# A change to a kernel

A Trainium2 kernel in raw Bass. Each change is traced through the code before it is run; then its result is given, and at the end why.

## The inputs

From the reference program:

~~~python
kernel_name = 'mk_flamingo_gated_d4_seqx_r4_ddd3a8'
~~~

The reference program's inputs, by name, type and shape:

~~~text
x: float32 [4, 512, 256]
ctx_512: float32 [4, 64, 128]
g_xattn: float32 [4]
g_ffn: float32 [4]
L0_xattn_Wk: float32 [256, 256]
L0_xattn_bk: float32 [256]
L0_xattn_Wq: float32 [256, 256]
L0_xattn_bq: float32 [256]
L0_xattn_Wv: float32 [256, 256]
L0_xattn_bv: float32 [256]
L0_xattn_Wck: float32 [128, 256]
L0_xattn_bck: float32 [256]
L0_xattn_Wcq: float32 [256, 256]
L0_xattn_bcq: float32 [256]
L0_xattn_Wcv: float32 [128, 256]
L0_xattn_bcv: float32 [256]
L0_xattn_Wp: float32 [256, 256]
L0_xattn_bp: float32 [256]
L0_ffn_W_fc: float32 [1024, 256]
L0_ffn_b_fc: float32 [1024]
L0_ffn_A_fc: float32 [16, 256]
L0_ffn_B_fc: float32 [1024, 16]
L0_ffn_W_proj: float32 [256, 1024]
L0_ffn_b_proj: float32 [256]
L0_ffn_A_proj: float32 [16, 1024]
L0_ffn_B_proj: float32 [256, 16]
L1_xattn_Wq: float32 [256, 256]
L1_xattn_Wkv: float32 [512, 128]
L1_xattn_Wo: float32 [256, 256]
L1_ffn_W_in: float32 [256, 1024]
L1_ffn_b_in: float32 [1024]
L1_ffn_W_out: float32 [1024, 256]
L1_ffn_b_out: float32 [256]
L2_xattn_Wq: float32 [256, 256]
L2_xattn_bq: float32 [256]
L2_xattn_Wk: float32 [128, 256]
L2_xattn_bk: float32 [256]
L2_xattn_Wv: float32 [128, 256]
L2_xattn_bv: float32 [256]
L2_ffn_w_g: float32 [256, 8]
L2_ffn_c_fc: float32 [8, 256, 1024]
L2_ffn_c_proj: float32 [8, 1024, 256]
L3_xattn_ln1_g: float32 [256]
L3_xattn_ln1_b: float32 [256]
L3_xattn_ln2_g: float32 [256]
L3_xattn_ln2_b: float32 [256]
L3_xattn_a1_wq: float32 [16, 256, 32]
L3_xattn_a1_wk: float32 [16, 256, 32]
L3_xattn_a1_wv: float32 [16, 256, 32]
L3_xattn_a1_li1_w: float32 [512, 256]
L3_xattn_a1_li1_b: float32 [256]
L3_xattn_a1_lnx_g: float32 [256]
L3_xattn_a1_lnx_b: float32 [256]
L3_xattn_a1_lny_g: float32 [256]
L3_xattn_a1_lny_b: float32 [256]
L3_xattn_a1_ln3_g: float32 [256]
L3_xattn_a1_ln3_b: float32 [256]
L3_xattn_a1_li2_w: float32 [256, 1024]
L3_xattn_a1_li2_b: float32 [1024]
L3_xattn_a1_li3_w: float32 [1024, 256]
L3_xattn_a1_li3_b: float32 [256]
L3_xattn_a2_wq: float32 [16, 256, 32]
L3_xattn_a2_wk: float32 [16, 128, 32]
L3_xattn_a2_wv: float32 [16, 128, 32]
L3_xattn_a2_li1_w: float32 [512, 256]
L3_xattn_a2_li1_b: float32 [256]
L3_xattn_a2_lnx_g: float32 [256]
L3_xattn_a2_lnx_b: float32 [256]
L3_xattn_a2_lny_g: float32 [128]
L3_xattn_a2_lny_b: float32 [128]
L3_xattn_a2_ln3_g: float32 [256]
L3_xattn_a2_ln3_b: float32 [256]
L3_xattn_a2_li2_w: float32 [256, 1024]
L3_xattn_a2_li2_b: float32 [1024]
L3_xattn_a2_li3_w: float32 [1024, 256]
L3_xattn_a2_li3_b: float32 [256]
L3_ffn_gate_w: float32 [16, 256]
L3_ffn_gate_bias: float32 [16]
L3_ffn_gate_proj: float32 [16, 352, 256]
L3_ffn_up_proj: float32 [16, 352, 256]
L3_ffn_down_proj: float32 [16, 256, 352]
L3_ffn_shared_gate_w: float32 [704, 256]
L3_ffn_shared_up_w: float32 [704, 256]
L3_ffn_shared_down_w: float32 [256, 704]
~~~

## The kernel

This version passes the check below. Parts that the changes do not touch are left out, as marked.

~~~python
import concourse.bass as bass
from concourse import mybir
from contextlib import ExitStack
F32 = mybir.dt.float32
U32 = mybir.dt.uint32
BF16 = mybir.dt.bfloat16
ALU = mybir.AluOpType
ACT = mybir.ActivationFunctionType
AX, AXY = mybir.AxisListType.X, mybir.AxisListType.XY
RMAX = bass.bass_isa.ReduceOp.max
P = 128
B, T, C = 4, 512, 256
QT = T // P
NT = B * QT
KC = C // P
TC, CC = 64, 128
H = 16
FF = 4 * C
FC = FF // P
D0, D3 = 16, 32
SLOT = 32
# ... lines 22 to 25 left out
E3, I3 = 16, 352
# ... lines 27 to 44 left out
ROWS = ["b0v", "b0cv", "b0p", "b0proj", "b1out", "b2v", "ln1g", "ln1b", "ln2g", "ln2b",
# ... lines 46 to 56 left out
def program(nc, x_in, ctxT_in, ctx_in, gates_in, packs_in, lora_in, rows_in, e2_in, e3_in,
            slots2, yslots2, slots3, yslots3, out):
    ctx = ExitStack()
    with ctx:
        def sems(stage, names):
            return dict(**{n: ctx.enter_context(nc.semaphore(f"{stage}_{n}")) for n in names.split()})
# ... lines 63 to 69 stand in the diff
                   ("kv", 10368), ("wa", width("w0a") + width("w0f") + width("w1a")), ("wf", 2 * 2048 + FC)]
# ... lines 71 to 85 left out
        def region(name, off=0, n=None):
            a, size = LAY[name]
            n = size - off if n is None else n
            assert off + n <= at - a
            return arena[:, a + off:a + off + n]
        def view(name, pattern, start=0, cols=None, **k):
            return region(name, start, cols).rearrange(pattern, **k)
        PS = ctx.enter_context(nc.psum_tensor("PS", [P, 8, 512], F32))
        X = view("X", "p (t c) -> p t c", c=C)
        XN = view("V", "p (t c) -> p t c", 0, NT * C, c=C)
        XNT = view("V", "p (k n) -> p k n", 0, KC * NT * P, k=KC)
        ident = region("ident")
        ones = region("ones")
        small = region("small")
        tg = region("tgate")
        xn = view("xn", "p (t c) -> p t c", c=C)
        xT = view("xT", "p (k n) -> p k n", k=KC)
# ... lines 103 to 105 left out
        qT = view("qT", "p (k n) -> p k n", n=T)
        kT = view("kT", "p (k n) -> p k n", n=T)
# ... lines 108 to 111 left out
        row = {n: region("rows", i * C, C) for i, n in enumerate(ROWS)}
        gbias = region("rows", len(ROWS) * C, E3)
        def pack_views(names, start, name):
            off = start
# ... lines 116 to 127 left out
        W.update(pack_views(["w3a", "w3b", "w3g"], W3_OFF, "kv"))
# ... lines 129 to 140 stand in the diff
        assert LAY["kv"][0] + o3 <= at, (LAY["kv"][0] + o3, at)
# ... lines 142 to 145 left out
        def scratch(n):
            so[0] += n
            assert so[0] <= LAY["small"][1], so[0]
            return small[:, so[0] - n:so[0]]
# ... lines 150 to 154 left out
        rsum = scratch(64)
        rrec = scratch(64)
# ... lines 157 to 162 stand in the diff
        cround = scratch(1)
        wcomb = scratch(NT * NX3)
# ... lines 165 to 167 left out
        ld = sems("ld", "zeroed x ctx small w0a w0f w1a w1f w2a w3a w3b w3g stored ctx3")
        cst = sems("const", "step ready masks shifted packed")
        norm = sems("norm", "var rstd")
# ... lines 171 to 184 left out
            def link(self, ins):
                self.wait(self.mark(ins))
# ... lines 187 to 195 left out
        def dve_norm(ch, it, src, dst, n=QT, first=0):
# ... lines 197 to 208 left out
        def pool_norm(pool, it, n=QT):
            pool.wait_ge(norm["var"], it + 1)
            nc.gpsimd.tensor_tensor(rstd[:, 0:n], varp[:, 0:n], mhalf[:, 0:n], ALU.pow).then_inc(norm["rstd"], 1)
# ... lines 212 to 225 left out
        def pe_context(pe, s, kv, wk, wv, kT_src, vdup, ready):
            ready()
            for c in range(kv["nch"]):
                nc.tensor.matmul(PS[:, c, 0:B * TC], wk[:, c * P:(c + 1) * P], kT_src,
# ... lines 230 to 269 stand in the diff
        def widths(t, causal):
            return (list(range(t + 1)), (t + 1) * P) if causal else (list(range(t, QT)), T)
# ... lines 272 to 292 left out
        def sums_of(cfg, c):
            n = QT * 4 * per_chunk(cfg)
            return slice(c * n, (c + 1) * n)
# ... lines 296 to 415 left out
        def act_self(act, s, it, j, cfg):
# ... lines 417 to 434 left out
            def turn(n, first, count):
                t = STEPS[n][1]
                mine = [x for x in at_step[n][0] if x[1] == "a"]
                for r, _, kt in mine[first:first + count]:
                    act.wait_ge(s["pT_psum"], tally(cfg, it, "pT_psum", r + 1))
                    to, of = turn_copy(cfg, r, kt, t)
                    nc.scalar.activation(to, of, ACT.Copy).then_inc(s["pT_act"], 1)
            for n in range(len(STEPS) + 1):
                for half in range(2):
# ... lines 444 to 446 left out
                    if n >= 1:
                        turn(n - 1, half, 1)
                if n >= 1 and at_step[n - 1][1] is not None:
# ... lines 450 to 456 stand in the diff
            for i, (what, c) in enumerate(todo):
# ... lines 458 to 461 left out
            def top(n, hh):
                w = widths(STEPS[n][1], cfg["causal"])[1]
                m = n * 4 + hh
                v.wait_ge(s["scores"], tally(cfg, it, "scores", m + 1))
# ... lines 466 to 474 left out
                        ins = nc.vector.tensor_tensor(to, of, region("later").unsqueeze(1).to_broadcast([P, 4, P]),
                                                      ALU.mult)
# ... lines 477 to 479 left out
            for n in range(len(STEPS) + 1):
# ... lines 481 to 488 left out
                if n >= 1:
                    turn(n - 1, 1, 3)
                    out_ = at_step[n - 1][1]
                    if out_ is not None:
                        r, c = out_
# ... lines 494 to 530 stand in the diff
            for t in range(QT):
                pe.wait_ge(s["probs"], it * QT + t + 1)
                if t >= 1:
                    pe.wait_ge(s["pT"], (it * QT + t) * 2)
                for r in range(H // 2):
                    ins = nc.tensor.transpose(PS[:, 4 + r // 4, (r % 4) * P:(r % 4 + 1) * P],
                                              region("Pr", (t % 2) * 1024 + r * P, P), ident)
                    if r % 4 == 3:
# ... lines 539 to 558 stand in the diff
                nc.scalar.activation(pr, pr, ACT.Exp).then_inc(s["probs"], 1)
            exp(0)
            for t in range(QT):
                if t + 1 < QT:
# ... lines 563 to 586 stand in the diff
                ch.link(nc.vector.tensor_reduce(mx, sc, AX, ALU.max))
                nc.vector.tensor_tensor(
# ... lines 589 to 619 stand in the diff
                for c in range(nch):
                    ins = nc.tensor.matmul(PS[:, t // 2, (t % 2) * C:(t % 2 + 1) * C], qT[:, c, t * P:(t + 1) * P],
# ... lines 622 to 640 stand in the diff
                ch.link(nc.vector.scalar_tensor_tensor(out=xr, in0=bias.unsqueeze(1).to_broadcast([P, QT, C]), scalar=gate,
                                                       in1=xr, op0=ALU.mult, op1=ALU.add))
            for i in range(2):
                v.wait_ge(s["out_psum"], it * 2 + i + 1)
# ... lines 645 to 657 left out
                    ins = nc.tensor.matmul(PS[:, f % 4, :], cfg["w1"][:, k * FF + f * P:k * FF + (f + 1) * P], xT[:, k, :],
                                           start=k == 0, stop=k == KC - 1)
# ... lines 660 to 701 left out
        def scaled_copies(g, bb, g2=None, b2=None):
            def a():
                ins = nc.scalar.activation(xT[:, 0, :], PS[:, 6, :], ACT.Identity, bias=bb[:, 0:1], scale=g[:, 0:1])
                if g2 is not None:
                    ins = nc.scalar.activation(xT2[:, 0, :], PS[:, 6, :], ACT.Identity, bias=b2[:, 0:1],
                                               scale=g2[:, 0:1])
# ... lines 708 to 713 left out
                ins.then_inc(xf["xT_dve"], 1)
# ... lines 715 to 723 stand in the diff
            nc.tensor.matmul(PS[:, 3, 0:8], region("shift"), b0qk, start=True, stop=True).then_inc(cst["shifted"], 1)
        def dve_biases(v, ch):
            v.wait_ge(cst["shifted"], 1)
            ch.link(nc.vector.tensor_copy(bqm[:, 4:8], PS[:, 3, 1:8:2]))
            nc.vector.tensor_scalar(bqm[:, 0:4:2], w0["bq"][:, 0:4:2], D0 ** -0.5, None, ALU.mult)
            nc.vector.tensor_scalar(bqm[:, 1:4:2], bqm[:, 4:6], D0 ** -0.5, None, ALU.mult)
            nc.vector.tensor_tensor(bk0, w0["bk"][:, 0:4:2], bqm[:, 6:8], ALU.add).then_inc(cst["masks"], 1)
# ... lines 731 to 752 left out
        def value3(kt, h):
            return V3[:, kt, h * D3:(h + 1) * D3]
# ... lines 755 to 767 stand in the diff
        sq = sems("quant", "lora_psum folded amax all w1scale w1")
# ... lines 769 to 772 left out
        sd = sems("l1ffn", "win_psum win_act win_dve amax amax_all scale xq_act xq h_psum h hq_act hq out_psum "
# ... lines 774 to 934 left out
                        ins = nc.tensor.matmul(PS[:, 6 + c, :], w2["wq"][:, k * C + c * P:k * C + (c + 1) * P],
                                               xT[:, k, :], start=k == 0, stop=k == KC - 1)
# ... lines 937 to 967 left out
                nc.vector.tensor_scalar(k2T[:, c, :], PS[:, c, 0:B * TC], w2["bk"][:, c:c + 1], None, ALU.add
                                        ).then_inc(s["kv"], 1)
# ... lines 970 to 978 left out
                nc.vector.tensor_copy(v2b, v2[:, bass.ds(b, 1), :].rearrange("p b e -> p (b e)")).then_inc(s["vb"], 1)
# ... lines 980 to 983 left out
                    nc.vector.tensor_scalar(qT[:, c, :], PS[:, 6 + c, :], w2["bq"][:, c:c + 1], None, ALU.add
                                            ).then_inc(s["q"], 1)
# ... lines 986 to 1019 left out
        etile = region("Pr", 0, 4096)
# ... lines 1021 to 1078 left out
        def dve_rank(ch, val, rank, e, n=NT):
# ... lines 1080 to 1510 left out
            def batch(jj, i, last=False):
                j = jj * 3 + i
                pe.wait_ge(s[f"w{i}"], jj * 16 + 16)
                pe.wait_ge(s["xT"], j + 1)
                for c, n in enumerate(IC3):
                    pe.wait_ge(s["hidden"], j * 3 + (SH + c - 2))
                    for up in range(2):
                        for k in range(KC):
                            off = up * 2 * I3 + k * I3 + c * P
                            ins = nc.tensor.matmul(PS[0:n, 2 * c + up, 0:BN], wbuf3[i][:, off:off + n],
                                                   xsT3[i][:, k, :], start=k == 0, stop=k == KC - 1)
                        ins.then_inc((s["act_in"], s["dve_in"])[up], 1)
                if i < 2:
                    transposes(jj, i + 1)
                elif not last:
                    transposes(jj + 1, 0)
                pe.wait_ge(s["copied"], j + 3)
                for t in range(ST3):
                    for c, n in enumerate(IC3):
                        if t == 0:
                            pe.wait_ge(s["hidden"], j * 3 + (SH + c + 1))
                        ins = nc.tensor.matmul(PS[:, 7, t * C:(t + 1) * C], hid3[c][0:n, t * P:(t + 1) * P],
                                               wbuf3[i][0:n, 4 * I3 + c * C:4 * I3 + (c + 1) * C],
                                               start=c == 0, stop=c == len(IC3) - 1)
                ins.then_inc(s["o_psum"], 1)
# ... lines 1536 to 1552 left out
                nc.vector.tensor_copy(xsT3[i].rearrange("p k n -> p (k n)"), PS[:, 6, :]).then_inc(s["xT"], 1)
            def batch(jj, i, first=False, last=False):
                j = jj * 3 + i
                for c, n in enumerate(IC3):
                    v.wait_ge(s["dve_in"], j * 3 + (SH + c + 1))
                    v.wait_ge(s["extra"], j * 3 + (SH + c + 2))
                    nc.vector.tensor_tensor(hid3[c][0:n, :], gate3[c][0:n, :], PS[0:n, 2 * c + 1, 0:BN], ALU.mult
                                            ).then_inc(s["hidden"], 1)
                if not (last and i == 2):
                    rows_copy(j + 1, (i + 1) % 3)
                if not first:
                    v.wait_ge(s[f"y{i}_stored"], jj * 16)
                v.wait_ge(s["o_psum"], j + (SO + 1))
                nc.vector.tensor_copy(ys3[i], PS[:, 7, :]).then_inc(s["copied"], 1)
# ... lines 1567 to 1625 left out
        s3k = sems("kv3", "tok xT_psum xT kv_psum kv_ready")
        ca, cd = scaled_copies(w3["xg"], w3["xb"], w3["yg"], w3["yb"])
        c3s = dict(after=c0s, nq=4, nch=4, d=D3, causal=False, wq=w3["wq"], wk=w3["wk"], wv=w3["wv"], xq=xT, xkv=xT2,
                   evac=dict(q="d", k="a", v="d"), dve_q=q3_on_dve, act_k=k3_on_act, dve_v=v3_on_dve,
                   values=value3, shares=region("xT", 0, T), copy_x_act=ca, copy_x_dve=cd)
        c3o = dict(nch=4, wo=w3["li1"])
# ... lines 1632 to 1640 stand in the diff
        ctx3 = xT.rearrange("p k n -> p (k n)")[:, 0:B * 2 * TC]
        def pe_context3(pe):
            pe.wait_ge(ld["w3b"], 16)
            pe.wait_ge(s3k["tok"], 1)
            for b in range(B):
                ins = nc.tensor.transpose(PS[:, 0, b * P:(b + 1) * P], xn[:, b, 0:CC], ident)
            ins.then_inc(s3k["xT_psum"], 1)
            pe_context(pe, s3k, kv3, w3b["wk"], w3b["wv"], ctx3.rearrange("p (b j n) -> p b j n", b=B, j=2)[:, :, 0, :],
                       lambda b: ctx3[:, b * P:(b + 1) * P], lambda: pe.wait_ge(s3k["xT"], 1))
            pe.wait_ge(s3k["kv_ready"], kv_count(kv3))
        def dve_context3(v, base):
            ch = Chain(v, dve_step, base)
            v.wait_ge(ld["ctx3"], 16)
            dve_norm(ch, N_CTX, lambda t: ctok[:, t, :], lambda t: xn[:, t, 0:CC]).then_inc(s3k["tok"], 1)
            v.wait_ge(s3k["xT_psum"], 1)
# ... lines 1656 to 1662 stand in the diff
                ch.link(nc.vector.tensor_tensor(x1, x, r.unsqueeze(1).to_broadcast([P, QT, C]), op))
        def dve_add(v, s, it, bank0, terms, bias, ch):
# ... lines 1665 to 1667 left out
            for i in range(2):
                v.wait_ge(s["out_psum"], it * 2 + i + 1)
# ... lines 1670 to 1674 left out
        def dve_l3a(v, base):
            of = lambda z: (lambda t: z[:, t, :])
            def first_norms(b, ch):
# ... lines 1678 to 1680 left out
                dve_affine(ch, row["ln1g"], row["ln1b"])
# ... lines 1682 to 1688 stand in the diff
                dve_add(v, sf, b * 2 + B, 4, [xo, x1], row["a1li3b"], ch)
                ch.link(dve_norm(ch, nb + 3, of(xo), of(xn), first=2))
# ... lines 1691 to 1697 stand in the diff
                for term in (row["a2li3b"].unsqueeze(1).to_broadcast([P, QT, C]), x1):
# ... lines 1699 to 1712 left out
            ch = Chain(v, dve_step, ch.after(B - 1))
# ... lines 1714 to 1720 stand in the diff
            sp.dma_start(X, x_in.rearrange("(t p) c -> p t c", p=P)).then_inc(ld["x"], 16)
            sp.dma_start(region("ctx"), ctxT_in).then_inc(ld["ctx"], 16)
            sp.dma_start(region("rows"), rows_in.rearrange("a n -> (a n)").partition_broadcast(P)).then_inc(ld["small"], 16)
            sp.dma_start(region("gates"), gates_in.rearrange("a n -> (a n)").partition_broadcast(P)).then_inc(ld["small"], 16)
# ... lines 1725 to 1754 left out
        def _(pool):
            g = nc.gpsimd
            n = [0]
            def link(ins):
                n[0] += 1
                ins.then_inc(cst["step"], 1)
                pool.wait_ge(cst["step"], n[0])
# ... lines 1762 to 1770 left out
            g.memset(region("V"), 0.0)
# ... lines 1772 to 1785 stand in the diff
            g.tensor_copy(causal16[:, :], region("causal"))
# ... lines 1787 to 1790 left out
            for to, of in ((wq0, w0["wq"]), (wk0, w0["wk"])):
                to = to.rearrange("p (k h x e) -> p k h x e", k=4, h=4, x=2)
                of = of.rearrange("p (k x h s) -> p k x h s", k=4, x=2, h=4)
                for x in range(2):
                    last = g.tensor_copy(to[:, :, :, x, :], of[:, :, x, :, 0:D0])
# ... lines 1796 to 1800 left out
            def quantise_w1():
                pool.wait_ge(sq["w1scale"], 1)
                for i, w in enumerate((w1f["winT"], w1f["wout"])):
# ... lines 1804 to 1807 left out
                    link(g.tensor_scalar(w, w, 127.0, -128.0, ALU.min, ALU.max))
# ... lines 1809 to 1816 stand in the diff
            pool_logits(pool, logits2())
# ... lines 1818 to 1825 left out
        def _(pe):
# ... lines 1827 to 1833 left out
            def w1_here():
                pe.wait_ge(ld["w1a"], 16)
                pe.wait_ge(s0k["kv_ready"], kv_count(kv0))
            pe_context(pe, s1k, kv1, w1["wk"], w1["wv"], ctxT, lambda b: ctxdup[:, b].rearrange("p j n -> p (j n)"), w1_here)
            pe.wait_ge(s1k["kv_ready"], kv_count(kv1))
# ... lines 1839 to 1841 left out
            with pe.Fori(0, B) as b:
# ... lines 1843 to 1854 stand in the diff
            pe_logits(pe, logits2())
            pe.wait_ge(s2m["masks"], 1)
            masks = temps[:, 2 * NT * E2:4 * NT * E2]
            nc.tensor.matmul(PS[:, 0, 0:2 * NT * E2], region("upto"), masks, start=True, stop=True)
# ... lines 1859 to 1864 left out
            with pe.Fori(0, B) as b:
                j = b * 4 + J_G
                pe_self(pe, ss, b, j, c3s)
                pe.wait_ge(ss["pT_dve"], y_done(c3s, b, 3))
# ... lines 1869 to 1875 stand in the diff
            pe_logits(pe, logits3())
            pe.wait_ge(s3m["chosen"], 1)
            nc.tensor.matmul(PS[:, 0, 0:NT * E3], region("upto"), chosen3, start=True, stop=True)
# ... lines 1879 to 1885 left out
        def _(act):
            act.wait_ge(ld["small"], 48)
            nc.scalar.activation(tg, region("gates"), ACT.Tanh).then_inc(gate_ready, 1)
# ... lines 1889 to 1891 left out
            with act.Fori(0, B) as b:
                act_self(act, ss, b, b * 3, c0s)
# ... lines 1894 to 1900 stand in the diff
            act.wait_ge(s2m["diff"], 1)
# ... lines 1902 to 1905 left out
            act.wait_ge(ld["w3b"], 16)
            with act.Fori(0, B) as b:
                j = b * 4 + J_G
# ... lines 1909 to 1915 stand in the diff
# ... lines 1916 to 1920 left out
        def _(v):
            ch = Chain(v, dve_step)
# ... lines 1923 to 1936 stand in the diff
            for op, (first, second), (op0, op1) in (("scale", (None, ROUND), (ALU.mult, ALU.add)),
# ... lines 1938 to 1941 left out
                    ins = nc.vector.tensor_scalar(w, w, inv if op == "scale" else first, sc if op == "back" else second,
                                                  op0, op1)
# ... lines 1944 to 1950 left out
            nc.vector.reciprocal(aw[:, 32:48], aw[:, 16:32]).then_inc(sq["w1scale"], 1)
# ... lines 1952 to 1956 left out
            xnt = lambda t: xn[:, t, :]
# ... lines 1958 to 1973 stand in the diff
# ... lines 1974 to 1981 left out
            v.memset(scratch(1), 0.0).then_inc(done, 1)
# ... lines 1983 to 2037 left out
    rows = [x0["bv"], x0["bcv"], x0["bp"], f0["b_proj"], f1["b_out"], x2["bv"], x3["ln1_g"], x3["ln1_b"],
            x3["ln2_g"], x3["ln2_b"], x3["a1_li1_b"], x3["a1_li3_b"], x3["a2_li1_b"], x3["a2_li3_b"], f3["gate_bias"]]
# ... lines 2040 to 2063 left out
    scratch = [nc.dram_tensor(name, (n, C), F32, kind="Internal").ap()
               for name, n in (("slots2", S2 + 2 * NT * P), ("yslots2", S2 + P), ("slots3", NB3 * ST3 * P),
                                ("yslots3", NB3 * ST3 * P))]
# ... lines 2067 to 2071 left out
~~~

## The check

Each version is built for the chip and then run in the instruction-level simulator with its race detector on. The run must end, and the outputs must be finite and agree with the reference within bounds. A version can fail by a data race, a semaphore race, a deadlock, NaN or inf, wrong values, a read of memory that it has not written, or a refusal by the build. The simulator fills memory that was never written with NaN and refuses most reads of bytes that still belong to an earlier tile.

## Change 1, to the kernel above

~~~diff
--- before.py
+++ after.py
@@ -63,7 +63,7 @@
         LAY, at = {}, 0
         regions = [("X", NT * C), ("rows", NROWS),
                    ("ident", P), ("ones", P), ("causal", P), ("later", P), ("upto", P), ("shift", P), ("ctx", 3 * B * TC),
-                   ("in16", 8), ("in32", 4), ("in64", 2), ("lower", E3 * E3), ("gates", 8),
+                   ("in16", 8), ("in64", 2), ("lower", E3 * E3), ("gates", 8),
                    ("tgate", 8), ("small", 860),
                    ("qT", 4 * T), ("kT", 4 * T), ("V", QT * 512), ("y", QT * 512), ("spare", 1024),
                    ("xn", QT * C), ("xT", KC * T), ("yT", KC * T), ("Pr", 2 * 1024), ("PT", 2 * 1024),
@@ -129,12 +129,19 @@
         KV3_OFF = W3_OFF + width("w3a") + width("w3b") + width("w3g")
         win = region("Pr", 0, 2 * FF)
         def kv_views(name, off, d):
-            nch = H * d // P
-            kb = region(name, off, nch * B * (P // d) * TC).rearrange("p (c b n) -> p c b n", c=nch, b=B)
-            off += nch * B * (P // d) * TC
-            nv = H // 2 * 2 * (d + 1)
-            vb = region(name, off, B * nv).rearrange("p (b r e) -> p b r e", b=B, r=H // 2)
-            return dict(k=kb, v=vb, d=d, nch=nch), off + B * nv
+            nch, per = H * d // P, SLOT // d * TC
+            w = nch * per + H * d
+            both = region(name, off, B * w).rearrange("p (b w) -> p b w", b=B)
+            kb = both[:, :, 0:nch * per].rearrange("p b (c n) -> p c b n", c=nch)
+            vb = both[:, :, nch * per:w].rearrange("p b (r e) -> p b r e", r=H // 2)
+            off += B * w
+            mine = region(name, off, w)
+            keys, vals = mine[:, 0:nch * per].rearrange("p (c n) -> p c n", c=nch), mine[:, nch * per:w]
+            off += w
+            shares = region(name, off, H * d // P * T).rearrange("p (c n) -> p c n", c=nch)
+            off += H * d // P * T
+            return dict(k=kb, v=vb, d=d, nch=nch, heads=SLOT // d, shares=shares, both=both,
+                        mine=mine, keys=keys, vals=vals), off
         kv0, o1 = kv_views("kv", 0, D0)
         kv1, o1 = kv_views("kv", o1, D0)
         kv3, o3 = kv_views("kv", KV3_OFF, D3)
@@ -157,6 +164,7 @@
         amax = scratch(16)
         mhalf = scratch(4)
         em = scratch(2)
+        parity = scratch(2)
         bqm = scratch(8)
         bk0 = scratch(2)
         carrier = scratch(1)
@@ -230,40 +238,35 @@
                                  start=True, stop=True).then_inc(s["kv_psum"], 1)
             for b in range(B):
                 nc.tensor.matmul(PS[:, 4 + b, 0:H * kv["d"]], vdup(b), wv, start=True, stop=True).then_inc(s["kv_psum"], 1)
-        def dve_context(v, s, kv, inmask, bk, bv, tmp, ch):
-            hc = P // kv["d"]
+        def dve_context(v, s, kv, bk, bv, tmp, ch):
+            heads = kv["heads"]
             for c in range(kv["nch"]):
                 v.wait_ge(s["kv_psum"], c + 1)
-                src = PS[:, c, 0:B * TC]
-                if bk is not None:
-                    t = tmp[:, c * B * TC:(c + 1) * B * TC]
-                    ch.link(nc.vector.tensor_scalar(t, src, bk[:, c:c + 1], None, ALU.add))
-                    src = t
-                for b in range(B):
-                    nc.vector.tensor_tensor(
-                        kv["k"][:, c, b, :].rearrange("p (h n) -> p h n", h=hc),
-                        src[:, b * TC:(b + 1) * TC].unsqueeze(1).to_broadcast([P, hc, TC]),
-                        inmask.unsqueeze(2).to_broadcast([P, hc, TC]), ALU.mult).then_inc(s["kv_ready"], 1)
+                src = PS[:, c, 0:B * TC].rearrange("p (b n) -> p b n", b=B)
+                for x in range(heads):
+                    dst = kv["k"][:, c, :, x * TC:(x + 1) * TC]
+                    if heads == 1:
+                        ins = nc.vector.tensor_copy(dst, src)
+                    elif bk is not None:
+                        ins = nc.vector.tensor_scalar(dst, src, bk[:, c:c + 1], parity[:, x:x + 1], ALU.add, ALU.mult)
+                    else:
+                        ins = nc.vector.tensor_scalar(dst, src, parity[:, x:x + 1], None, ALU.mult)
+                    ins.then_inc(s["kv_ready"], 1)
             for b in range(B):
                 v.wait_ge(s["kv_psum"], kv["nch"] + b + 1)
                 src = PS[:, 4 + b, 0:H * kv["d"]]
                 if bv is not None:
-                    at0 = kv["nch"] * B * TC + b * H * kv["d"]
-                    t = tmp[:, at0:at0 + H * kv["d"]]
+                    t = tmp[:, b * H * kv["d"]:(b + 1) * H * kv["d"]]
                     ch.link(nc.vector.tensor_tensor(t, src, bv, ALU.add))
                     src = t
                 vb = kv["v"][:, b].rearrange("p r (j e) -> p r j e", j=2)
                 for j in range(2):
                     nc.vector.tensor_scalar(
-                        vb[:, :, j, 0:kv["d"]],
-                        src.rearrange("p (r j e) -> p r j e", j=2, e=kv["d"])[:, :, j, :],
+                        vb[:, :, j, :], src.rearrange("p (r j e) -> p r j e", j=2, e=kv["d"])[:, :, j, :],
                         half[:, j:j + 1], None, ALU.mult).then_inc(s["kv_ready"], 1)
-                    nc.vector.tensor_copy(vb[:, :, j, kv["d"]:kv["d"] + 1],
-                                          half[:, j:j + 1].unsqueeze(1).to_broadcast([P, H // 2, 1])
-                                          ).then_inc(s["kv_ready"], 1)
         half = region("in64")
         def kv_count(kv):
-            return kv["nch"] * B + B * 4
+            return kv["nch"] * kv["heads"] + B * 2
         STEPS = [(g, t) for g in range(G) for t in range(QT)]
         NS = len(STEPS) * 4
         SELF_SEMS = ("proj_psum proj_act proj_dve scores nmax probs pT_psum pT_act pT_dve rrec av raw")
@@ -450,7 +453,7 @@
                     c = at_step[n - 1][1][1]
                     act.wait_ge(s["av"], tally(cfg, it, "av", c + 1))
                     nc.scalar.activation(qT[:, c, :], PS[:, 7, :], ACT.Copy).then_inc(s["raw"], 1)
-        def dve_self(v, s, it, j, cfg):
+        def dve_self(v, s, it, j, cfg, ch):
             v.wait_ge(xf["xT_psum"], XT(j))
             cfg["copy_x_dve"]()
             todo = projections(cfg)
@@ -494,37 +497,47 @@
                         v.wait_ge(s["probs"], tally(cfg, it, "probs", n * 4))
                         if c >= 1:
                             v.wait_ge(s["pT_psum"], tally(cfg, it, "pT_psum", outs_of(cfg)[c - 1] + 1))
-                        sums = rsum[:, sums_of(cfg, c)]
-                        nc.vector.reciprocal(cfg["shares"].rearrange("p (n e) -> p n e", e=cfg["d"]),
-                                             sums.unsqueeze(2).to_broadcast([P, T // cfg["d"], cfg["d"]])
-                                             ).then_inc(s["rrec"], 1)
+                        share = rrec[:, sums_of(cfg, c)]
+                        ch.link(nc.vector.reciprocal(share, rsum[:, sums_of(cfg, c)]))
+                        nc.vector.tensor_copy(cfg["shares"].rearrange("p (n e) -> p n e", e=cfg["d"]),
+                                              share.unsqueeze(2).to_broadcast([P, T // cfg["d"], cfg["d"]])
+                                              ).then_inc(s["rrec"], 1)
                         v.wait_ge(s["pT_psum"], tally(cfg, it, "pT_psum", r + 1))
                         v.wait_ge(s["raw"], tally(cfg, it, "raw", c + 1))
                         nc.vector.tensor_tensor(qT[:, c, :], qT[:, c, :], PS[:, 4 + r % 3, :], ALU.mult
                                                 ).then_inc(s["pT_dve"], 1)
-        CROSS_SEMS = "q_psum q scores shifted probs pT_psum pT heads y"
+        CROSS_SEMS = "mine q_psum q scores shifted probs pT_psum pT shares av share_psum share y"
+        def strips_of(kv):
+            if kv["nch"] == 2:
+                return [(0, 0), (1, 1), (0, 2), (1, 3), (1, 0), (0, 1), (1, 2), (0, 3)]
+            return [(c + 2 * (x ^ hh % 2), hh) for c in range(2) for x in range(2) for hh in range(4)]
+        def share_of(c):
+            return region("Pr", c * T, T)
+        def av_bank(c):
+            return (6, 7, 4, 5)[c]
+        def pT_of(r):
+            return region(("PT", "y")[r // 4], r % 4 * T, T)
         def pe_cross(pe, s, it, j, b, cfg):
             kv = cfg["kv"]
+            nch, d, n4 = kv["nch"], kv["d"], 4 // kv["nch"]
             if cfg["norm"]:
                 pe_features(pe, j)
-            for c in range(kv["nch"]):
-                if c >= 2:
-                    pe.wait_ge(s["q"], it * 4 + (c - 1) * (4 // kv["nch"]))
+            for c in range(nch):
                 for k in range(KC):
-                    ins = nc.tensor.matmul(PS[:, 6 + c % 2, :], cfg["wq"][:, k * H * kv["d"] + c * P:k * H * kv["d"] + (c + 1) * P],
+                    ins = nc.tensor.matmul(PS[:, 8 - nch + c, :], cfg["wq"][:, k * H * d + c * P:k * H * d + (c + 1) * P],
                                            xT[:, k, :], start=k == 0, stop=k == KC - 1)
-                ins.then_inc(s["q_psum"], 4 // kv["nch"])
+                ins.then_inc(s["q_psum"], n4)
             pe.wait_ge(s["q"], it * 4 + 4)
+            pe.wait_ge(s["mine"], it + 1)
             def scores(t):
                 if t >= 2:
                     pe.wait_ge(s["shifted"], it * QT + t - 1)
-                per = (P // kv["d"]) * TC
-                for c in range(kv["nch"]):
-                    bank, col = divmod(c * per, 512)
-                    ins = nc.tensor.matmul(PS[:, 2 * (t % 2) + bank, col:col + per],
-                                           cfg["q"][:, c, t * P:(t + 1) * P],
-                                           kv["k"][:, c, bass.ds(b, 1), :].rearrange("p b n -> p (b n)"),
-                                           start=True, stop=True)
+                per = kv["heads"] * TC
+                for c, hh in strips_of(kv):
+                    bank, col = divmod((4 * c + hh) * per, 512)
+                    rows = slice(SLOT * hh, SLOT * hh + SLOT)
+                    ins = nc.tensor.matmul(PS[:, 2 * (t % 2) + bank, col:col + per], cfg["q"][rows, c, t * P:(t + 1) * P],
+                                           kv["keys"][rows, c, :], start=True, stop=True)
                 ins.then_inc(s["scores"], 1)
             scores(0)
             scores(1)
@@ -539,20 +552,32 @@
                         ins.then_inc(s["pT_psum"], 1)
                 if t + 2 < QT:
                     scores(t + 2)
-                pe.wait_ge(s["pT"], (it * QT + t) * 2 + 2)
-                if t >= 1:
-                    pe.wait_ge(s["y"], it * QT + t)
-                for r in range(H // 2):
-                    col = (r % 4) * 2 * (kv["d"] + 1)
-                    ins = nc.tensor.matmul(PS[:, 6 + r // 4, col:col + 2 * (kv["d"] + 1)],
-                                           region("PT", (t % 2) * 1024 + r * P, P),
-                                           kv["v"][:, bass.ds(b, 1), r, :].rearrange("p b e -> p (b e)"),
-                                           start=True, stop=True)
-                ins.then_inc(s["heads"], 1)
+            pe.wait_ge(s["pT"], (it * QT + QT) * 2)
+            pairs, rows = P // (2 * d), 2 * d
+            for c in range(nch):
+                for i in range(pairs):
+                    r = c * pairs + i
+                    ins = nc.tensor.matmul(PS[rows * i:rows * (i + 1), av_bank(c), :], kv["vals"][:, r * rows:(r + 1) * rows],
+                                           pT_of(r), start=True, stop=True)
+                ins.then_inc(s["av"], n4)
+                if c == 0:
+                    pe.wait_ge(s["shifted"], it * QT + QT)
+                    pe.wait_ge(s["shares"], it * 4 + 4)
+                    for x in range(nch):
+                        for t in range(QT):
+                            ins = nc.tensor.transpose(PS[:, x, t * P:(t + 1) * P], kv["shares"][:, x, t * P:(t + 1) * P], ident)
+                        ins.then_inc(s["share_psum"], n4)
         def act_cross(act, s, it, j, b, cfg):
+            kv = cfg["kv"]
+            n4 = 4 // kv["nch"]
             if cfg["norm"]:
                 act.wait_ge(xf["xT_psum"], XT(j))
                 cfg["copy_x_act"]()
+            for c in range(kv["nch"]):
+                if cfg["q_on"][c] == "a":
+                    act.wait_ge(s["q_psum"], it * 4 + (c + 1) * n4)
+                    nc.scalar.activation(cfg["q"][:, c, :], PS[:, 8 - kv["nch"] + c, :], ACT.Copy, scale=cfg["scale"]
+                                         ).then_inc(s["q"], n4)
             def exp(t):
                 act.wait_ge(s["shifted"], it * QT + t + 1)
                 pr = region("Pr", (t % 2) * 1024, 1024)
@@ -563,24 +588,38 @@
                     exp(t + 1)
                 for i in range(2):
                     act.wait_ge(s["pT_psum"], (it * QT + t) * 2 + i + 1)
-                    nc.scalar.activation(region("PT", (t % 2) * 1024 + i * 512, 512), PS[:, 4 + i, :], ACT.Copy
+                    to = region(("PT", "y")[i], 0, 4 * T).rearrange("p (r n) -> p r n", r=4)[:, :, t * P:(t + 1) * P]
+                    nc.scalar.activation(to, PS[:, 4 + i, :].rearrange("p (r n) -> p r n", r=4), ACT.Copy
                                          ).then_inc(s["pT"], 1)
+            for c in range(kv["nch"]):
+                act.wait_ge(s["share_psum"], it * 4 + (c + 1) * n4)
+                nc.scalar.activation(share_of(c), PS[:, c, :], ACT.Copy).then_inc(s["share"], n4)
         def dve_cross(v, s, it, j, b, cfg, ch):
             kv = cfg["kv"]
+            nch, d, n4 = kv["nch"], kv["d"], 4 // kv["nch"]
+            nc.vector.tensor_copy(kv["mine"], kv["both"][:, bass.ds(b, 1), :].rearrange("p b w -> p (b w)")
+                                  ).then_inc(s["mine"], 1)
             if cfg["norm"]:
                 v.wait_ge(xf["xT_psum"], XT(j))
                 cfg["copy_x_dve"]()
-            for c in range(kv["nch"]):
-                v.wait_ge(s["q_psum"], it * 4 + (c + 1) * (4 // kv["nch"]))
-                if cfg["bq"] is not None:
-                    nc.vector.tensor_scalar(cfg["q"][:, c, :], PS[:, 6 + c % 2, :], cfg["bq"][:, c:c + 1], cfg["scale"],
-                                            ALU.add, ALU.mult).then_inc(s["q"], 4 // kv["nch"])
-                else:
-                    nc.vector.tensor_scalar(cfg["q"][:, c, :], PS[:, 6 + c % 2, :], cfg["scale"], None, ALU.mult
-                                            ).then_inc(s["q"], 4 // kv["nch"])
-            def shift(t):
+            for c in range(nch):
+                if cfg["q_on"][c] == "d":
+                    v.wait_ge(s["q_psum"], it * 4 + (c + 1) * n4)
+                    of = PS[:, 8 - nch + c, :]
+                    if cfg["bq"] is not None:
+                        ins = nc.vector.tensor_scalar(cfg["q"][:, c, :], of, cfg["bq"][:, c:c + 1], cfg["scale"],
+                                                      ALU.add, ALU.mult)
+                    else:
+                        ins = nc.vector.tensor_scalar(cfg["q"][:, c, :], of, cfg["scale"], None, ALU.mult)
+                    ins.then_inc(s["q"], n4)
+            def sums(t):
+                v.wait_ge(s["probs"], it * QT + t + 1)
+                p = region("Pr", (t % 2) * 1024, 1024).rearrange("p (h n) -> p h n", n=TC)
+                return nc.vector.tensor_reduce(rsum[:, t * H:(t + 1) * H], p, AX, ALU.add)
+            for t in range(QT):
                 v.wait_ge(s["scores"], it * QT + t + 1)
                 if t >= 2:
+                    sums(t - 2)
                     v.wait_ge(s["pT_psum"], (it * QT + t - 1) * 2)
                 sc = PS[:, 2 * (t % 2):2 * (t % 2) + 2, :].rearrange("p a (h n) -> p a h n", n=TC)
                 mx = nmax[:, t * H:(t + 1) * H]
@@ -589,31 +628,24 @@
                     region("Pr", (t % 2) * 1024, 1024).rearrange("p (a h n) -> p a h n", a=2, n=TC), sc,
                     mx.rearrange("p (a h) -> p a h", a=2).unsqueeze(3).to_broadcast([P, 2, H // 2, TC]), ALU.subtract
                     ).then_inc(s["shifted"], 1)
-            shift(0)
-            shift(1)
-            for t in range(QT):
-                if t + 2 < QT:
-                    shift(t + 2)
-                v.wait_ge(s["heads"], it * QT + t + 1)
-                o = PS[:, 6:8, 0:H // 2 * (kv["d"] + 1)].rearrange("p a (h e) -> p a h e", e=kv["d"] + 1)
-                rr = rrec[:, t * H:(t + 1) * H].rearrange("p (a h) -> p a h", a=2).unsqueeze(3)
-                ch.link(nc.vector.reciprocal(rr, o[:, :, :, kv["d"]:kv["d"] + 1]))
-                yt = cfg["y"][:, t, :].rearrange("p (a h e) -> p a h e", a=2, e=kv["d"])
-                nc.vector.tensor_tensor(yt, o[:, :, :, 0:kv["d"]], rr.to_broadcast([P, 2, H // 2, kv["d"]]),
-                                        ALU.mult).then_inc(s["y"], 1)
-        OUT_SEMS = "yT_psum yT_even yT_odd out_psum"
-        def pe_turn_y(pe, s, it, cfg, y_wait):
-            nch = cfg["nch"]
-            y_wait()
+            sums(QT - 2)
+            ch.link(sums(QT - 1))
+            ch.link(nc.vector.reciprocal(rrec, rsum))
             for c in range(nch):
-                if c >= 2:
-                    pe.wait_ge(s[("yT_even", "yT_odd")[c % 2]], it * 2 + (c // 2) * (4 // nch))
-                for t in range(QT):
-                    ins = nc.tensor.transpose(PS[:, 6 + c % 2, t * P:(t + 1) * P],
-                                              cfg["y"][:, t, c * P:(c + 1) * P], ident)
-                ins.then_inc(s["yT_psum"], 4 // nch)
-            pe.wait_ge(s["yT_even"], it * 2 + 2)
-            pe.wait_ge(s["yT_odd"], it * 2 + 2)
+                n = P // d
+                of = rrec.rearrange("p (t h) -> p t h", t=QT)[:, :, c * n:(c + 1) * n]
+                nc.vector.tensor_copy(kv["shares"][:, c, :].rearrange("p (t h e) -> p t h e", t=QT, e=d),
+                                      of.unsqueeze(3).to_broadcast([P, QT, n, d])).then_inc(s["shares"], n4)
+            for c in range(nch):
+                v.wait_ge(s["av"], it * 4 + (c + 1) * n4)
+                v.wait_ge(s["share"], it * 4 + (c + 1) * n4)
+                if cfg["adds"]:
+                    ch.link(nc.vector.tensor_tensor(share_of(c), PS[:, av_bank(c), :], share_of(c), ALU.mult))
+                    ins = nc.vector.tensor_tensor(qT[:, c, :], qT[:, c, :], share_of(c), ALU.add)
+                else:
+                    ins = nc.vector.tensor_tensor(qT[:, c, :], PS[:, av_bank(c), :], share_of(c), ALU.mult)
+                ins.then_inc(s["y"], n4)
+        OUT_SEMS = "out_psum"
         def pe_out(s, cfg):
             nch = cfg["nch"]
             for t in range(QT):
@@ -622,19 +654,6 @@
                                            cfg["wo"][:, c * C:(c + 1) * C], start=c == 0, stop=c == nch - 1)
                 if t % 2:
                     ins.then_inc(s["out_psum"], 1)
-        def act_yT(act, s, it, cfg):
-            for c in range(0, cfg["nch"], 2):
-                act.wait_ge(s["yT_psum"], it * 4 + (c + 1) * (4 // cfg["nch"]))
-                nc.scalar.activation(qT[:, c, :], PS[:, 6, :], ACT.Copy).then_inc(s["yT_even"], 4 // cfg["nch"])
-        def dve_yT(v, s, it, cfg):
-            for c in range(1, cfg["nch"], 2):
-                v.wait_ge(s["yT_psum"], it * 4 + (c + 1) * (4 // cfg["nch"]))
-                nc.vector.tensor_copy(qT[:, c, :], PS[:, 7, :]).then_inc(s["yT_odd"], 4 // cfg["nch"])
-        def dve_yT_add(v, s, it):
-            for c in range(2):
-                v.wait_ge(s["yT_psum"], it * 4 + (c + 1) * 2)
-                nc.vector.tensor_tensor(qT[:, c, :], qT[:, c, :], PS[:, 6 + c, :], ALU.add
-                                        ).then_inc(s[("yT_even", "yT_odd")[c]], 2)
         def dve_residual(v, s, it, b, bank0, gate, bias, ch, src=None):
             if bias is not None:
                 xr = X[:, bass.ds(b * QT, QT), :]
@@ -715,9 +734,7 @@
             return a, d
         w0, w0f, w1, w3, w3b = W["w0a"], W["w0f"], W["w1a"], W["w3a"], W["w3b"]
         V0 = region("V", 0, QT * H * SLOT).rearrange("p (t h x e) -> p t h x e", t=QT, h=H // 2, x=2)
-        y0 = region("y", 0, QT * H * D0).rearrange("p (t c) -> p t c", t=QT)
         V3 = region("V", 0, QT * H * D3).rearrange("p (t c) -> p t c", t=QT)
-        y3 = region("y", 0, QT * H * D3).rearrange("p (t c) -> p t c", t=QT)
         wq0, wk0 = region("spare", T, 2 * C), w0["wq"][:, 0:2 * C]
         b0qk = region("wa", width("w0a") - 12, 8)
         def pe_shift():
@@ -755,13 +772,13 @@
         c0s = dict(after=None, nq=2, nch=2, d=D0, causal=True, wq=wq0, wk=wk0, wv=w0["wv"], xq=xT, xkv=xT,
                    evac=dict(q="a", k="d", v="d"), act_q=q0_on_act, dve_k=k0_on_dve,
                    dve_v=v0_on_dve, values=value0, shares=region("spare", 0, T), copy_x_act=plain_copy_act, copy_x_dve=plain_copy_dve)
-        c0c = dict(kv=kv0, norm=False, wq=w0["wcq"], bq=w0["bcq"], scale=D0 ** -0.5, y=y0, q=kT)
-        c0o = dict(nch=2, y=y0, wo=w0["wp"])
+        c0c = dict(kv=kv0, norm=False, wq=w0["wcq"], bq=w0["bcq"], scale=D0 ** -0.5, q=kT, q_on="dd", adds=True)
+        c0o = dict(nch=2, wo=w0["wp"])
         c0f = dict(w1=w0f["wfc"], w2=w0f["wproj"], b1=w0f["bfc"],
                   copy_x_act=plain_copy_act, copy_x_dve=plain_copy_dve)
-        c1c = dict(kv=kv1, norm=True, wq=w1["wq"], bq=None, scale=D0 ** -0.5, y=y0, q=qT,
+        c1c = dict(kv=kv1, norm=True, wq=w1["wq"], bq=None, scale=D0 ** -0.5, q=qT, q_on="da", adds=False,
                   copy_x_act=plain_copy_act, copy_x_dve=plain_copy_dve)
-        c1o = dict(nch=2, y=y0, wo=w1["wo"])
+        c1o = dict(nch=2, wo=w1["wo"])
         s0k, s1k = sems("kv0", "kv_psum kv_ready"), sems("kv1", "kv_psum kv_ready")
         ss, sc_, so_, sf = (sems("self", SELF_SEMS), sems("cross", CROSS_SEMS), sems("outproj", OUT_SEMS),
                             sems("ffn", FFN_SEMS))
@@ -1632,9 +1649,9 @@
         ca, cd = scaled_copies(w3["g3"], w3["b3"])
         c3f = dict(w1=w3["li2"], w2=w3["li3"], b1=w3["bh"], copy_x_act=ca, copy_x_dve=cd)
         ca, cd = scaled_copies(w3b["xg"], w3b["xb"])
-        c3c = dict(kv=kv3, norm=True, wq=w3b["wq"], bq=None, scale=D3 ** -0.5, y=y3, q=qT,
+        c3c = dict(kv=kv3, norm=True, wq=w3b["wq"], bq=None, scale=D3 ** -0.5, q=qT, q_on="dada", adds=False,
                   copy_x_act=ca, copy_x_dve=cd)
-        c3p = dict(nch=4, y=y3, wo=w3b["li1"])
+        c3p = dict(nch=4, wo=w3b["li1"])
         ca, cd = scaled_copies(w3b["g3"], w3b["b3"])
         c3g = dict(w1=w3b["li2"], w2=w3b["li3"], b1=w3b["bh"], copy_x_act=ca, copy_x_dve=cd)
         ctok = region("ctx", 0, B * CC).rearrange("p (b c) -> p b c", b=B)
@@ -1656,7 +1673,7 @@
             v.wait_ge(ld["w3b"], 16)
             nc.vector.tensor_scalar(ctx3, PS[:, 0, :], w3b["yg"][:, 0:1], w3b["yb"][:, 0:1], ALU.mult, ALU.add
                                     ).then_inc(s3k["xT"], 1)
-            dve_context(v, s3k, kv3, region("in32"), None, None, None, ch)
+            dve_context(v, s3k, kv3, None, None, None, ch)
             return ch.after()
         def dve_affine(ch, g, bb):
             for x, r, op in ((xn, g, ALU.mult), (x1, bb, ALU.add)):
@@ -1682,7 +1699,7 @@
                 dve_norm(ch, nb + 1, of(x1), of(xn)).then_inc(xf["xn_ready"], 1)
             def batch_row(b, ch, last=False):
                 nb, j = b * 6 + N_G, b * 4 + J_G
-                dve_self(v, ss, b, j, c3s)
+                dve_self(v, ss, b, j, c3s, ch)
                 dve_add(v, so_, b * 2 + 2 * B, 0, [x1], row["a1li1b"], ch)
                 dve_norm(ch, nb + 2, of(xo), of(xn), first=2).then_inc(xf["xn_ready"], 1)
                 dve_ffn(v, sf, b * 2 + B, j + 1, c3f)
@@ -1691,7 +1708,6 @@
                 dve_affine(ch, row["ln2g"], row["ln2b"])
                 dve_norm(ch, nb + 4, of(x1), of(xn)).then_inc(xf["xn_ready"], 1)
                 dve_cross(v, sc_, b + 2 * B, j + 2, b, c3c, ch)
-                dve_yT(v, so_, b + 2 * B, c3p)
                 dve_add(v, so_, b * 2 + (2 * B + 1), 0, [x1], row["a2li1b"], ch)
                 dve_norm(ch, nb + 5, of(xo), of(xn), first=2).then_inc(xf["xn_ready"], 1)
                 dve_ffn(v, sf, b * 2 + (B + 1), j + 3, c3g)
@@ -1714,7 +1730,7 @@
             batch_row(B - 1, ch, last=True)
             v.memset(scratch(1), 0.0).then_inc(done, 1)
             return ch.after()
-        DVE1_STEPS, DVE3_STEPS = 30, 41
+        DVE1_STEPS, DVE3_STEPS = 30, 43
         block = ctx.enter_context(nc.Block())
         @block.sync
         def _(sp):
@@ -1772,14 +1788,14 @@
             g.iota(batch_u[:, :], pattern=[[1, NB3]], base=0, channel_multiplier=0)
             g.iota(lane_u[:, :], pattern=[[0, 1]], base=0, channel_multiplier=1)
             g.iota(spare_u[:, :], pattern=[[P, 2 * NT]], base=S2, channel_multiplier=1)
-            for name in ("ones", "later", "upto", "in16", "in32", "in64", "lower"):
+            for name in ("ones", "later", "upto", "in16", "in64", "lower"):
                 last = g.memset(region(name), 1.0)
             link(last)
             link(select(ident, [[-1, P]], ALU.not_equal, 1.0, 0, 1))
             link(select(region("causal"), [[-1, P]], ALU.is_ge, NEG, 0, 1))
             link(select(region("later"), [[-1, P]], ALU.is_gt, 0.0, 0, 1))
             link(select(region("upto"), [[1, P]], ALU.is_ge, 0.0, 0, -1))
-            for name, w in (("in16", 16), ("in32", 32), ("in64", 64)):
+            for name, w in (("in16", 16), ("in64", 64)):
                 link(select(region(name), [[-w, P // w]], ALU.is_ge, 0.0, 0, 1))
                 link(select(region(name), [[w, P // w]], ALU.is_ge, 0.0, w - 1, -1))
             g.tensor_copy(ident16[:, :], ident)
@@ -1809,8 +1825,14 @@
                     g.tensor_tensor(w, w, inv, ALU.mult).then_inc(sq["w1"], 1)
             pool_norm(pool, N_L01)
             quantise_w1()
-            with pool.Fori(1, 3 * B) as it:
-                pool_norm(pool, it)
+            def batch(b, last=False):
+                pool_norm(pool, b * 3 + 1)
+                pool_norm(pool, b * 3 + 2)
+                if not last:
+                    pool_norm(pool, b * 3 + 3)
+            with pool.Fori(0, B - 1) as b:
+                batch(b)
+            batch(B - 1, last=True)
             pool_l1ffn(pool)
             with pool.Fori(0, B) as b:
                 pool_norm(pool, N_E + b)
@@ -1843,12 +1865,12 @@
                 pe_self(pe, ss, b, b * 3, c0s)
                 pe.wait_ge(ss["pT_dve"], y_done(c0s, b, 1))
                 pe_cross(pe, sc_, b * 2, None, b, c0c)
-                pe_turn_y(pe, so_, b * 2, c0o, lambda: pe.wait_ge(sc_["y"], b * 2 * QT + QT))
+                pe.wait_ge(sc_["y"], b * 2 * QT + QT)
                 pe_out(so_, c0o)
                 pe.wait_ge(sq["folded"], 1)
                 pe_ffn(pe, sf, b, b * 3 + 1, c0f)
                 pe_cross(pe, sc_, b * 2 + 1, b * 3 + 2, b, c1c)
-                pe_turn_y(pe, so_, b * 2 + 1, c1o, lambda: pe.wait_ge(sc_["y"], b * 2 * QT + 2 * QT))
+                pe.wait_ge(sc_["y"], b * 2 * QT + 2 * QT)
                 pe_out(so_, c1o)
             pe_l1ffn(pe)
             pe_l2a(pe)
@@ -1869,7 +1891,7 @@
                 pe_out(so_, c3o)
                 pe_ffn(pe, sf, b * 2 + B, j + 1, c3f)
                 pe_cross(pe, sc_, b + 2 * B, j + 2, b, c3c)
-                pe_turn_y(pe, so_, b + 2 * B, c3p, lambda: pe.wait_ge(sc_["y"], b * QT + (2 * B * QT + QT)))
+                pe.wait_ge(sc_["y"], b * QT + (2 * B * QT + QT))
                 pe_out(so_, c3p)
                 pe_ffn(pe, sf, b * 2 + (B + 1), j + 3, c3g)
             pe.wait_ge(ld["w3g"], 16)
@@ -1894,7 +1916,6 @@
                 act_cross(act, sc_, b * 2, None, b, c0c)
                 act_ffn(act, sf, b, b * 3 + 1, c0f)
                 act_cross(act, sc_, b * 2 + 1, b * 3 + 2, b, c1c)
-                act_yT(act, so_, b * 2 + 1, c1o)
             act_l1ffn(act)
             act_l2a(act)
             act_logits(act, logits2())
@@ -1909,7 +1930,6 @@
                 act_self(act, ss, b, j, c3s)
                 act_ffn(act, sf, b * 2 + B, j + 1, c3f)
                 act_cross(act, sc_, b + 2 * B, j + 2, b, c3c)
-                act_yT(act, so_, b + 2 * B, c3p)
                 act_ffn(act, sf, b * 2 + (B + 1), j + 3, c3g)
             act_logits(act, logits3())
             act.wait_ge(s3m["extra"], 1)
@@ -1923,14 +1943,14 @@
             v.wait_ge(cst["ready"], 1)
             v.wait_ge(ld["small"], 48)
             v.wait_ge(ld["w0a"], 16)
-            ch.link(nc.vector.tensor_reduce(em, region("in16").rearrange("p (a j) -> p j a", j=2), AX, ALU.add))
-            ch.link(nc.vector.tensor_scalar(em, em, D0 ** -0.5, None, ALU.mult))
+            ch.link(nc.vector.tensor_reduce(parity, region("in16").rearrange("p (a j) -> p j a", j=2), AX, ALU.add))
+            ch.link(nc.vector.tensor_scalar(em, parity, D0 ** -0.5, None, ALU.mult))
             dve_biases(v, ch)
-            dve_context(v, s0k, kv0, region("in16"), w0["bck"], row["b0cv"], region("y"), ch)
+            dve_context(v, s0k, kv0, w0["bck"], row["b0cv"], region("y"), ch)
             v.wait_ge(ld["w0f"], 16)
             nc.vector.tensor_reduce(amax[:, 0:1], w0f["wfc"], AX, ALU.max, apply_absolute_value=True)
             nc.vector.tensor_reduce(amax[:, 1:2], w0f["wproj"], AX, ALU.max, apply_absolute_value=True).then_inc(sq["amax"], 1)
-            dve_context(v, s1k, kv1, region("in16"), None, None, region("y"), ch)
+            dve_context(v, s1k, kv1, None, None, None, ch)
             v.wait_ge(sq["all"], 1)
             ch.link(nc.vector.tensor_scalar(amax[:, 4:6], amax[:, 6:8], 1.0 / 127.0, None, ALU.mult))
             ch.link(nc.vector.reciprocal(amax[:, 8:10], amax[:, 4:6]))
@@ -1958,16 +1978,14 @@
             def first_norm(b, ch):
                 dve_norm(ch, b * 3, x_tile(b), xnt).then_inc(xf["xn_ready"], 1)
             def batch_row(b, ch, last=False):
-                dve_self(v, ss, b, b * 3, c0s)
+                dve_self(v, ss, b, b * 3, c0s, ch)
                 dve_cross(v, sc_, b * 2, None, b, c0c, ch)
-                dve_yT_add(v, so_, b * 2)
                 dve_residual(v, so_, b * 2, b, 0, tg[:, 0:1], row["b0p"], ch, x_tile(b))
                 dve_norm(ch, b * 3 + 1, x_tile(b), xnt, first=2).then_inc(xf["xn_ready"], 1)
                 dve_ffn(v, sf, b, b * 3 + 1, c0f)
                 dve_residual(v, sf, b, b, 4, tg[:, 4:5], row["b0proj"], ch, x_tile(b))
                 dve_norm(ch, b * 3 + 2, x_tile(b), xnt, first=2).then_inc(xf["xn_ready"], 1)
                 dve_cross(v, sc_, b * 2 + 1, b * 3 + 2, b, c1c, ch)
-                dve_yT(v, so_, b * 2 + 1, c1o)
                 if not last:
                     first_norm(b + 1, ch)
                 dve_residual(v, so_, b * 2 + 1, b, 0, tg[:, 1:2], None, ch)
~~~

### Trace

1. Hunks in order.
   - `regions`: "in32" goes (4 columns).
   - `kv_views`: per-batch K and V side by side, plus `mine` and `shares`.
   - `parity = scratch(2)` is added.
   - `dve_context` writes per-parity K and unpadded V; `kv_count` changes.
   - `dve_self` takes `ch`, with a linked reciprocal into `rrec` and a broadcast copy.
   - `pe_cross`, `act_cross`, `dve_cross`: 32-row score strips, PT and y as transposed stores, AV into banks 6, 7, 4, 5, shares transposed into banks 0 to 3.
   - The yT functions and semaphores go; y0 and y3 go; the cfgs gain `q_on` and `adds`.
   - DVE3_STEPS goes 41 to 43. Pool's norm loop is regrouped. Callers are adjusted.

2. Space. For d=16: nch=2, per=2*64=128, w=256+256=512. The block is 4*512 + 512 + 2*512 = 3584; two make 7168, inside the kv size of 10368. For d=32: per=64, w=256+512=768, so 3072+768+2048=5888. The old kv3 took 4096+4*528=6208. It shrinks by 320 while `at` loses 4, so the assert still holds and no new neighbour is touched. `parity` adds 2 to "small", whose size stays 860. Most other `scratch` calls are left out, so that total cannot be formed.

3. K content. `parity` is the reduce of in16 as "p (a j) -> p j a": parity[p,j]=1 where (p//16)%2==j. It is linked before `em` reads it, and thus before `dve_context`. dst `kv["k"][:, c, :, x*TC:(x+1)*TC]` is [P,4,64], and so is src. The two pointer scalars bk and parity belong to one instruction, so they need one dtype; `parity` lies in the same scratch as the fp32 statistics and `bk` in the fp32 pack by its use with F32 tiles. kv_ready counts 2*2+4*2=12 for d=16 and 4*1+8=12 for d=32, equal to `nch*heads + B*2`.

4. Scores. Head of column (4c+hh)*128+64x is 8c+2hh+x for d=16. K is q rows 32hh..32hh+31, masked by parity x, so exactly that head survives. For d=32 the head is 4c+hh. `x ^ hh % 2` parses as x^(hh%2), and every (c,hh) occurs once. Start partitions 0, 32, 64, 96 are the legal tile rows.

5. Do strips collide? For nch=2 the bank order is 0,1,0,1,1,0,1,0; (1,3) and then (1,0) write one bank from different row tiles. The Trainium skill's PSUM page says such writes can raise a collision on the chip. Their bytes are disjoint and all sit on one in-order TensorE queue. Every one has start=True and accumulates nothing, so cleared bits do no harm. Whether the simulator reports overlap of row tiles on one queue is not stated; this remains a risk.

6. Transposed P. ACT writes PT (r 0..3) or y (r 4..7) at (r % 4)*512 + t*128; 4*512=2048 is the size of each. `pT_of(r)` reads the same places. Could an earlier reader still be at work? ACT's write follows pT_psum, incremented by a transpose that PE issued after all earlier reads, and the TensorE page gives in-order completion of matmuls. DVE's temporaries in y were finished before kv_ready, which PE awaited. No race there.

7. AV. For d=16: rows=32, pairs=4, outputs at partitions 0, 32, 64, 96; for d=32: rows=64, pairs=2. vals column r*2d+j*d+e lands on channel (2r+j)*d+e within chunk c. Contraction runs over 128 partitions, two heads of 64 keys, and `half` zeroes the foreign half. Values agree.

8. Banks. q goes to 6,7 or 4..7; PE waits q = it*4+4 (n4 per chunk, from DVE and ACT together, the full sum) before transposes into 4,5 and AV into 6,7. Banks 4,5 before the L3 cross were read by `dve_add(..., 4, ...)`, which precedes xn_ready. AV into 4,5 comes after `pe.wait_ge(s["pT"], (it * QT + QT) * 2)`. Share transposes into 0..3 come after `shifted` reaches it*4+4, so DVE has left scores. ACT reads bank c while PE fills bank c+1. `pe_out` writes 0,1 only after y, which followed `share`.

9. The Pr buffer. At t=2, `sums(0)` reads slot 0; then DVE waits pT_psum (it*4+1)*2, links the max, and overwrites slot 0. At t=3 the same for slot 1. After the loop `sums(2)` and linked `sums(3)` finish both slots; earlier sums complete in FIFO order, and the link precedes the reciprocal. ACT's `share_of(c)` write needs share_psum, which needs `shares`, issued after that link. PE's reads of Pr precede share_psum too. DVE reads of share_of wait for `share`.

10. `mine`. DVE copies batch b, counts it+1, and PE waits it+1 before scores. Overwriting b-1's copy: DVE had awaited every `av` chunk of that cross, all PE reads being earlier. Its source `both` was written by DVE with linked instructions since. kv["shares"] is rewritten only after the previous cross's `share`.

11. Deadlock walk, it=0. PE: q, mine, scores 0 and 1. DVE shifts 0 and 1; ACT exp 0 and 1; PE transposes 0, scores 2 (shifted>=1). DVE at t=2 needs probs 1 and pT_psum 2, both met. t=3 needs pT_psum 4; PE's t=1 needs pT 2, which ACT gives after exp(1). exp(2) and exp(3) follow. Then PE issues av for c=0 before asking for `shares`, which need only probs 4. The tail flows: share_psum, share, y. For c=1..3 `av` depends on nothing further.

12. Chain counts. Layers 0/1, old: 8+8=16 in the crosses. New: self 2, c0c 4+2+2=8, c1c 6, sum 16, so 30 stands. L3, old 8; new self 4 and cross 6, sum 10, so 41+2=43. Both agree.

13. Results. `rrec` holds (t h); shares[:, c] is (t h e), so block t is [token, 128 channels], and its transpose lands at PS[channel, c, t*128+token], matching AV. c0c keeps q in kT and adds share*AV to the self output in qT; c1c and c3c overwrite qT once all scores have read it. One PSUM operand per DVE instruction. y sums to 4 per cross, so PE's waits b*8+4, b*8+8 and b*4+36 fit.

14. Remains. Pool runs its=1..3*3, then 10, 11: the former 1..11. In `dve_self`, `share` is linked before its broadcast, and T/d equals the slice length. No printed line still uses the yT functions and semaphores, the cross `heads` semaphore, y0, y3 or in32.

15. No fault follows from printed lines. The riskiest new access is ACT's `share_of(c)` over Pr, closed by `pe.wait_ge(s["shares"], it * 4 + 4)` behind the linked sums. Residual risks are the unseen slack of "small" and row tiles sharing a bank. The forecast is a pass.

Verdict before the run: it passes the check (chance of passing: 80 in 100).

### Result

The version failed with a data race.

~~~text
PsumBankConflict: PSUM bank conflict (core 0): PE WRITE(PS) and the earlier PE WRITE(PS) both use PSUM bank 0, partitions 0-31, and nothing orders them: the earlier instruction is PE instruction #414 and engine PE is only synchronized with PE instructions through #413. PSUM collision: two Tensor Engine matmuls from different row tiles (stationary operands at SBUF partitions 0 and 64, tiling mode 32x128) write the same PSUM bank quadrant (partitions 0-127 and 0-127) without ordering. The PE array runs different row tiles of one tiling mode concurrently; on trn2 this is NRT error 1004 (PSUM_COLLISION) at 4 or more fp32 columns per matmul and silently wrong sums at 1-2 columns.
Prior Instruction I-1908 :  PE Matmult wait:S[cross_mine]>=R[PE_tmp_1163] out=[dt.float32@PS_set:[[4096, 128], [1, 128]]] in=[dt.float32@arena_set+28806:[[50978, 32], [1, 128]], dt.float32@arena_set+12422:[[50978, 32], [1, 128]]] start_tensor_calc=True stop_tensor_calc=True tile_size=(32, 128) tile_position=(0, 0) 
Current Instruction I-1910 :  PE Matmult out=[dt.float32@PS_set+256:[[4096, 128], [1, 128]]] in=[dt.float32@arena_set+3291398:[[50978, 32], [1, 128]], dt.float32@arena_set+3275014:[[50978, 32], [1, 128]]] start_tensor_calc=True stop_tensor_calc=True tile_size=(32, 128) tile_position=(64, 0) 
~~~

## Trying a fix

Step 5 found it: I-1908 is strip (0,0), row tile 0, bank 0; I-1910 is (0,2), row tile 64, still bank 0. Queue order does not satisfy this check. Four ordered phases per `scores(t)`, each bank having one row tile, are needed for both `nch` values.

~~~diff
--- before.py
+++ after.py
@@ -511,5 +511,6 @@
             if kv["nch"] == 2:
                 return [(0, 0), (1, 1), (0, 2), (1, 3), (1, 0), (0, 1), (1, 2), (0, 3)]
-            return [(c + 2 * (x ^ hh % 2), hh) for c in range(2) for x in range(2) for hh in range(4)]
+            return [(c + 2 * (x ^ hh % 2), hh) for i in range(2) for x in range(2) for c in range(2)
+                    for hh in (2 * i, 2 * i + 1)]
         def share_of(c):
             return region("Pr", c * T, T)
@@ -534,10 +535,13 @@
                     pe.wait_ge(s["shifted"], it * QT + t - 1)
                 per = kv["heads"] * TC
-                for c, hh in strips_of(kv):
+                for i, (c, hh) in enumerate(strips_of(kv)):
+                    if i and i % nch == 0:
+                        pe.wait_ge(s["scores"], (it * QT + t) * 4 + i // nch)
                     bank, col = divmod((4 * c + hh) * per, 512)
                     rows = slice(SLOT * hh, SLOT * hh + SLOT)
                     ins = nc.tensor.matmul(PS[:, 2 * (t % 2) + bank, col:col + per], cfg["q"][rows, c, t * P:(t + 1) * P],
                                            kv["keys"][rows, c, :], start=True, stop=True)
-                ins.then_inc(s["scores"], 1)
+                    if i % nch == nch - 1:
+                        ins.then_inc(s["scores"], 1)
             scores(0)
             scores(1)
@@ -618,5 +622,5 @@
                 return nc.vector.tensor_reduce(rsum[:, t * H:(t + 1) * H], p, AX, ALU.add)
             for t in range(QT):
-                v.wait_ge(s["scores"], it * QT + t + 1)
+                v.wait_ge(s["scores"], (it * QT + t + 1) * 4)
                 if t >= 2:
                     sums(t - 2)
~~~

Each phase holds `nch` matmuls, and inside it a bank sees one row tile. The wait on `scores` orders the next phase behind it. Both layouts give four increments per `t`, matching the DVE wait of `(it * QT + t + 1) * 4`, and PE waits only on increments already issued. No semaphore or space is added. The remaining risk is a later fault that the early stop hid, or a left-out reader of `scores`. Chance of passing: 77 in 100.

The patched version passed the check.

The pass confirms that ordering the strips cures the fault: within a phase each bank takes one row tile, and the `scores` wait orders the next phase, for both values of `nch`. Given up is the overlap between the phases of one `scores(t)`: within it at most two row tiles can now run side by side. The reordering for `nch == 4` was not tested alone, and the patched version was not run on a chip.

## Why change 1 failed

The deciding rule is in the Trainium skill's PSUM page: different row tiles may not access one bank at the same time, and software must order them. The earlier kernel multiplied all 128 rows at once in `scores`, so `scores` had no row tiles to keep apart.

A chip run of the failing version would be expected to fail too: the page gives error 1004 from 4 fp32 columns, and each strip writes 128 (64 for `nch == 4`).

The trace in hindsight. Step 5 found the hazard and then gave it too little weight. It listed the bank order correctly and cited the collision, but leaned on "Their bytes are disjoint and all sit on one in-order TensorE queue" and left the point as a "risk" that hung on what the simulator reports.

The PSUM page counts collisions by bank and quadrant, not by bytes. The TensorE page lets different row tiles start about 4 ns apart although they complete in order, so in-order issue does not keep them apart.

Step 15's "No fault follows from printed lines" is false, since `strips_of` and the score loop are printed; it also ranked `share_of(c)` as riskier than this. The recounts in steps 2 and 12 hold.

To carry over. When a change splits a matmul's contraction into row tiles, list bank and row tile for every matmul that no wait puts behind the completion of an earlier one: two different row tiles in one bank and quadrant can then collide, even with disjoint columns and even on one TensorE queue.
